# A change to a kernel

A Trainium2 kernel in raw Bass. Each change is traced through the code before it is run; then its result is given, and at the end why.

## The inputs

From the reference program:

~~~python
kernel_name = 'mk_sandwich_d1_jaxref_r8_140a74'
~~~

The reference program's inputs, by name, type and shape:

~~~text
L0_attn_x: float32 [2, 1024, 128]
L0_attn_wq: float32 [128, 1024]
L0_attn_wk_down: float32 [128, 64]
L0_attn_wv_down: float32 [128, 64]
L0_attn_wk_up: float32 [32, 128]
L0_attn_wv_up: float32 [32, 128]
L0_attn_wo: float32 [1024, 128]
L0_ffn_gate_weight: float32 [32, 128]
L0_ffn_gate_bias: float32 [32]
L0_ffn_w_gate: float32 [32, 128, 64]
L0_ffn_w_up: float32 [32, 128, 64]
L0_ffn_w_down: float32 [32, 64, 128]
L0_ffn_shared_w_gate: float32 [128, 64]
L0_ffn_shared_w_up: float32 [128, 64]
L0_ffn_shared_w_down: float32 [64, 128]
L0_ffn_anchor_w_gate: float32 [16, 128, 32]
L0_ffn_anchor_w_up: float32 [16, 128, 32]
L0_ffn_anchor_w_down: float32 [16, 32, 128]
~~~

## The kernel

This version passes the check below. Parts that the changes do not touch are left out, as marked.

~~~python
from contextlib import ExitStack
import concourse.bass as bass
from concourse import mybir
ACT = mybir.ActivationFunctionType
ALU = mybir.AluOpType
AX = mybir.AxisListType
F32 = mybir.dt.float32
F32R = mybir.dt.float32r
BF16 = mybir.dt.bfloat16
U32 = mybir.dt.uint32
P = 128
B, T, D = 2, 1024, 128
HEADS, GROUPS, HD, LAT = 8, 2, 128, 32
REP = HEADS // GROUPS
CH = 512
TPC = CH // P
CPB = T // CH
NCH = B * CPB
NT = B * T // P
SCALE = HD ** -0.5
EPS = 1e-5
QROWS = 3 * LAT
SHIFTS = 2
KROWS = QROWS + SHIFTS
MASK = -1e30
E, EI = 32, 64
L, LI = 16, 32
SI = 64
EG, ETOP, GTOP = 4, 6, 2
EPG = E // EG
ET, LT = E * EI // P, L * LI // P
MT = ET + LT + 1
SHARED = MT - 1
EQ, LQ = EI // ET, LI // LT
NU = NCH * MT
WROWS = 2 * E + L
ROUTED_SCALE, ANCHOR_ALPHA = 0.2, 0.1
BIG = 3.0e38
SENTINEL = 3.2e38
CHUNKS = [(b, c if b == 0 else CPB - 1 - c) for b in range(B) for c in range(CPB)]
CHUNK = [CPB * b + c for b, c in CHUNKS]
BLOCKS = [(b, c, g) for b, c in CHUNKS for g in range(GROUPS)]
NB = len(BLOCKS)
BANKS = 8
KTBUF = 4
ADDERS = ("POOL", "DVE")
SPLIT = (2, 3, 3, 3, 3, 3, 2, 2)
QRING = 3
HRING = 3
WSPLITS = [list(range(0, MT, 3)), list(range(0, MT, 3)), list(range(0, MT, 3))[::-1]]
OVER_K = 2 * CH // P
ROUTE = (("POOL", 90), ("DVE", 120), ("POOL", 25), ("DVE", 60), ("POOL", 65), ("DVE", 25), ("POOL", 145), ("DVE", 50), ("DVE", 90), ("DVE", 90),
         ("POOL", 230), ("DVE", 30), ("POOL", 25), ("DVE", 20), ("POOL", 40), ("ACT", 32), ("POOL", 40))
ROUTE_STEPS = len(ROUTE)
ROUTED = {k: n for n, k in enumerate(k for k in range(NU) if k % MT != SHARED)}
def kts(n):
    return TPC * (BLOCKS[n][1] + 1)
def first_col(n, kt):
    return P * max(0, kt - TPC * BLOCKS[n][1])
def pack(cols):
    return 4 if cols == P else 2 if cols == 2 * P else 1
def p1_steps(n):
    c = BLOCKS[n][1]
    out = []
    for i in range(TPC) if n else reversed(range(TPC)):
        own = pack(P * (i + 1))
        out += [("p1", n, i, j, 0, 1) for j in range(REP) if c]
        out += [("p1", n, i, j, c, own) for j in range(0, REP, own)]
    return out
def p1_cols(ev):
    _, n, i, j, h, wide = ev
    return CH if h < BLOCKS[n][1] else P * (i + 1)
def on_diagonal(n, kt):
    return kt >= TPC * BLOCKS[n][1]
def p2_steps(n):
    out = []
    for kt in range(kts(n)):
        at = first_col(n, kt)
        if on_diagonal(n, kt):
            out.append(("p2", n, kt, 0, REP, at, P))
            at += P
        if at < CH:
            w = CH // (CH - at)
            w = 4 if w == 4 else 2 if w == 2 else 1
            out += [("p2", n, kt, j, w, at, CH - at) for j in range(0, REP, w)]
    return out
def part_heads(n, part):
    return (SPLIT[n], REP) if part else (0, SPLIT[n])
def parts_of(ev):
    return {part for part in range(len(ADDERS)) if ev[3] < part_heads(ev[1], part)[1] and part_heads(ev[1], part)[0] < ev[3] + ev[4]}
def buffers():
    held, at, was = [None] * KTBUF, {}, {}
    turn = list(range(KTBUF))
    for n in range(NB):
        for kt in range(kts(n)):
            own = turn.pop(0)
            if kt == 0:
                first = own
            else:
                turn.append(own)
            at[n, kt], was[n, kt], held[own] = own, held[own], (n, kt)
        turn.append(first)
    name = {at[NB - 1, kt]: k for k, kt in enumerate((1, 2, 3, 0))}
    return {x: name[own] for x, own in at.items()}, was
WARM = 14
HOLD = 6
SECOND = 0.9
ROUTE_RANK = (5.5, 100, 121, 142)
ROUTE_PACE = (0.2, 0.8, 0.8, 0.8)
HOP = 10
PE_DEPTH = 17
DMA_TRIP = {"q_hi_dma": 330, "q_dma": 330, "k_hi_dma": 220, "k_dma": 220, "s_dma": 160, "x_load": 200, "load": 800, "store": 200, "tail_store": 200}
class Order:
    def __init__(self):
        self.steps = {}
        self.bank = {}
        self.before = {}
    def step(self, engine, ev, cost, rank, *after, bank=0, until=None):
        assert ev not in self.steps, ev
        self.steps[ev] = (engine, cost, rank, [a for a in after if a], bank, until)
    def settle(self):
        steps = self.steps
        left = {ev: len(set(s[3])) for ev, s in steps.items()}
        next_of = {}
        for ev, s in steps.items():
            for a in set(s[3]):
                next_of.setdefault(a, []).append(ev)
        end, lists = {}, {"PE": [], "DVE": [], "ACT": [], "POOL": [], "SP": [], "landing": []}
        free = dict.fromkeys(lists, 0)
        ready = {e: [] for e in lists}
        users = [None] * BANKS
        for ev in steps:
            if not left[ev]:
                ready[steps[ev][0]].append(ev)
        def banks_at(width):
            opens = []
            for b in range(0, BANKS, width):
                at = 0
                for u in users[b:b + width]:
                    gone = steps[u][5] if u else None
                    at = max(at, 0 if u is None else end[gone] + HOP if gone in end else 1 << 60)
                mate = users[b ^ 1]
                opens.append((at, width == 1 and (mate is None or steps[mate][5] in end), b))
            return opens
        while any(ready.values()):
            best = None
            for engine, found in ready.items():
                options = []
                for ev in found:
                    _, _, rank, after, width, _ = steps[ev]
                    at = max([free[engine]] + [end[a] + HOP for a in after if steps[a][0] != engine])
                    if width:
                        at = max(at, min(banks_at(width))[0])
                    options.append((at, rank, ev))
                if options:
                    soon = min(o[0] for o in options)
                    pick = min((o for o in options if o[0] <= soon), key=lambda o: o[1])
                    if best is None or pick[0] < best[0]:
                        best = pick
            at, _, ev = best
            assert at < 1 << 60, ev
            engine, cost, _, _, width, _ = steps[ev]
            if width:
                b = min((now > at, lone, now, b) for now, lone, b in banks_at(width))[3]
                self.bank[ev] = b
                self.before[ev] = [u for u in dict.fromkeys(users[b:b + width]) if u]
                users[b:b + width] = [ev] * width
            ready[engine].remove(ev)
            lists[engine].append(ev)
            free[engine] = at + cost
            end[ev] = at + cost + (PE_DEPTH if engine == "PE" else DMA_TRIP[ev[0]] if engine == "SP" else 0)
            for nx in next_of.get(ev, ()):
                left[nx] -= 1
                if not left[nx]:
                    ready[steps[nx][0]].append(nx)
        assert len(end) == len(steps), [ev for ev in steps if ev not in end][:9]
        self.ends = end
        return lists
def plan():
    o = Order()
    step = o.step
    def chunk_of(n):
        b, c, _ = BLOCKS[n]
        return CPB * b + c
    def leaves(user, parts=range(len(ADDERS))):
        if user is None:
            return []
        n, kt = user
        return [("pv", n, kt), *(("add", n, kt, part) for part in parts)] if kt else [("ones", n)]
    step("SP", ("x_load",), 320, 0)
    step("ACT", ("w_load",), 100, 0)
    step("landing", ("small_in",), 300, 0)
    step("landing", ("x_first",), 60, 0.1)
    step("landing", ("wq_landed",), 200, 0.2)
    step("landing", ("late_in",), 500, 0.3)
    step("PE", ("warm",), 560, 0, bank=1, until=("warm",))
    step("POOL", ("consts",), 220, 0)
    step("ACT", ("unit_rows",), 170, 0, ("w_load",))
    step("DVE", ("up_scale",), 15, 0.5, ("small_in",))
    step("POOL", ("wk3",), 80, 0.5, ("small_in",))
    step("DVE", ("wkv_split",), 55, 1.3, ("small_in",))
    step("PE", ("am",), 180, 1.05, ("wq_landed",), ("up_scale",), bank=1, until=("a_lo",))
    step("ACT", ("a3_hi",), 45, 1.05, ("am",))
    step("DVE", ("a3_lo",), 45, 1.05, ("a3_hi",))
    step("ACT", ("a_hi",), 38, 1.55, ("a3_lo",))
    step("DVE", ("a_lo",), 45, 1.55, ("a_hi",))
    step("DVE", ("gw_split",), 40, 4, ("small_in",))
    step("PE", ("am2",), 110, 1.78, ("late_in",), bank=1, until=("m_copy",))
    step("ACT", ("m_copy",), 45, 1.78, ("am2",))
    step("DVE", ("xn_mom", 0), 150, 1, ("x_first",))
    step("POOL", ("xn_rstd", 0), 110, 0, ("xn_mom", 0))
    step("DVE", ("xn_nrm0",), 75, 1, ("xn_rstd", 0))
    step("ACT", ("xn_nrm", 0), 75, 1, ("xn_rstd", 0))
    step("PE", ("xT", 0), 50, 1, ("xn_nrm", 0), ("xn_nrm0",), bank=1, until=("xT_lo", 0))
    step("PE", ("hold",), 130, 0.5, ("xT", 0), bank=1, until=("hold",))
    step("ACT", ("xT_hi", 0), 60, 1, ("xT", 0))
    step("DVE", ("xT_lo", 0), 69, 1, ("xT_hi", 0))
    step("PE", ("vproj", 0), 140, 2.3, ("xT_lo", 0), ("wkv_split",), bank=1, until=("v_copy", 0))
    step("ACT", ("v_copy", 0), 45, 2.3, ("vproj", 0))
    for g in range(GROUPS):
        rank = 1.85 if g else 0.7
        step("PE", ("k0", g), 70, rank, ("xT_lo", 0), ("wk3",), bank=1, until=("k0_lo", g))
        step("ACT", ("k0_hi", g), 60, rank, ("k0", g))
        step("DVE", ("k0_lo", g), 69, rank, ("k0_hi", g))
    for j in range(REP):
        rank = 0.75 + 0.02 * j
        step("PE", ("q0", j), 70, rank, ("xT_lo", 0), ("a3_lo",), bank=1, until=("q0_lo", j))
        step("ACT", ("q0_hi", j), 60, rank, ("q0", j))
        step("DVE", ("q0_lo", j), 69, rank, ("q0_hi", j))
    fed = {}
    for c in range(1, NCH):
        rank = 2.2 if c == 1 else c + 1.5
        step("DVE", ("xn_mom", c), 126, rank, ("late_in",), ("xn_nrm", c - 1), ("xT_lo", 0) if c == 1 else ("q0_lo", REP - 1))
        step("POOL", ("xn_rstd", c), 170, rank, ("xn_mom", c))
        step("ACT", ("xn_nrm", c), 165, rank, ("xn_rstd", c), ("xT", c - 1), c == 1 and ("q0_hi", REP - 1))
        step("PE", ("xT", c), 110, rank, ("xn_nrm", c), bank=1, until=("xT_lo", c))
        step("ACT", ("xT_hi", c), 60, rank, ("xT", c))
        step("DVE", ("xT_lo", c), 69, rank, ("xT_hi", c))
        step("PE", ("kproj", c), 70, rank, ("xT_lo", c), ("wkv_split",), bank=1, until=("k_lo", c))
        step("ACT", ("k_hi", c), 60, rank, ("kproj", c), fed.get(c - 1) and ("k_dma", c - 1))
        step("DVE", ("k_lo", c), 69, rank, ("k_hi", c), fed.get(c - 1) and ("k_dma", c - 1))
        step("SP", ("k_hi_dma", c), 120, rank, ("k_hi", c))
        step("SP", ("k_dma", c), 60, rank, ("k_lo", c), ("k_hi_dma", c))
        step("PE", ("vproj", c), 140, rank + 0.3, ("xT_lo", c), ("wkv_split",), bank=1, until=("v_copy", c))
        step("ACT", ("v_copy", c), 45, rank + 0.3, ("vproj", c))
        fed[c] = True
    for n in range(NB):
        b, c, g = BLOCKS[n]
        m = chunk_of(n)
        rank = n + 0.2 if n > 1 else SECOND
        if n:
            step("PE", ("proj", n), 70, rank, ("xT_lo", m), ("a_lo",), bank=1, until=("q_lo", n))
            step("ACT", ("q_hi", n), 60, rank, ("proj", n), n >= 2 and ("q_dma", n - 1))
            step("DVE", ("q_lo", n), 69, rank, ("q_hi", n), n >= 2 and ("q_dma", n - 1))
            step("SP", ("q_hi_dma", n), 130, rank, ("q_hi", n), n >= QRING and p2_steps(n - QRING)[-1])
            step("SP", ("q_dma", n), 60, rank, ("q_lo", n), ("q_hi_dma", n))
        ks = [("k_dma", CPB * b + cc) if CPB * b + cc else ("k0_lo", g) for cc in range(c + 1)]
        vs = [("v_copy", CPB * b + cc) for cc in range(c + 1)]
        steps = p1_steps(n)
        for x, ev in enumerate(steps):
            rank = n + 0.9 * x / len(steps) + 0.9
            _, _, i, j, h, wide = ev
            cols = p1_cols(ev)
            peak = ("max", *ev[1:])
            qs = [("q_dma", n)] if n else [("q0_lo", jj) for jj in range(j, j + wide)]
            step("PE", ev, wide * max(19, cols * 23 // CH) + 16 * (h == c), rank, *qs, *ks, ("consts",), bank=1, until=peak)
            step("DVE", peak, 15 + wide * cols * 104 // 1000, rank, ev, n >= 2 and ("nm_split", n - 2))
        step("DVE", ("nm_split", n), 45, n + 1, *[("max", *ev[1:]) for ev in steps], n >= 1 and ("shift", n - 1))
        step("PE", ("shift", n), 60, n + 1, ("nm_split", n), bank=1, until=("shift_copy", n))
        step("ACT", ("shift_copy", n), 60, n + 1, ("shift", n), n >= 2 and ("s_dma", n - 2))
        step("SP", ("s_dma", n), 60, n + 1, ("shift_copy", n))
        steps = p2_steps(n)
        for x, ev in enumerate(steps):
            _, _, kt, j, w, at, own = ev
            rank = n + 2 + x / len(steps)
            cols = CH - first_col(n, kt)
            masked = on_diagonal(n, kt) and at == first_col(n, kt)
            step("PE", ev, max(19, own * w * 23 // CH) + 25 * masked, rank, ("s_dma", n), b and ("unit_rows",), bank=1, until=("exp", *ev[1:]))
            step("ACT", ("exp", *ev[1:]), 22 + w * own * 80 // 1000, rank, ev, *leaves(WAS[n, kt]))
            if ev == [e for e in steps if e[2] == kt][-1]:
                exps = [("exp", *e[1:]) for e in steps if e[2] == kt]
                step("PE", ("pv", n, kt), 10 + cols * 17 // 100, rank - 0.2, *exps, *vs, kt and ("pv", n, kt - 1),
                     bank=0 if kt else 1, until=("yl", n))
                for part, engine in enumerate(ADDERS):
                    if kt:
                        j, end = part_heads(n, part)
                        cost = 18 + (end - j) * cols * 215 // 1000 if engine == "POOL" else 15 + (end - j) * cols * 105 // 1000
                        step(engine, ("add", n, kt, part), cost, rank - 0.1, ("pv", n, 0), *[e for e in exps if part in parts_of(e)], kt > 1 and ("add", n, kt - 1, part))
        step("PE", ("ones", n), 10 + CH * 17 // 100, n + 2.9, *(("add", n, kts(n) - 1, part) for part in range(len(ADDERS))), bank=1, until=("recip", n))
        step("DVE", ("recip", n), 170, n + 2, ("ones", n))
        step("DVE", ("yl", n), 70, n + 2, ("recip", n), ("pv", n, kts(n) - 1), n >= GROUPS and ("post_out", n // GROUPS - 1))
    for m in range(NCH):
        rank = GROUPS * m + 3.6
        prior = m >= 1
        step("PE", ("post_out", m), 190, rank, ("yl", GROUPS * m + 1), ("yl", GROUPS * m), bank=1, until=("post_nrm", m))
        step("DVE", ("post_mom", m), 126, rank, ("post_out", m))
        step("POOL", ("post_rstd", m), 170, rank, ("post_mom", m))
        step("ACT", ("post_nrm", m), 165, rank, ("post_rstd", m), prior and ("post_T", m - 1))
        step("POOL", ("post_add", m), 129, rank, ("post_nrm", m))
        rank, pace = ROUTE_RANK[m], ROUTE_PACE[m]
        step("DVE", ("post_mom2", m), 126, rank, ("post_add", m))
        step("POOL", ("post_rstd2", m), 170, rank, ("post_mom2", m))
        step("ACT", ("post_nrm2", m), 165, rank, ("post_rstd2", m))
        step("PE", ("post_T", m), 110, rank, ("post_nrm2", m), bank=1, until=("post_T_lo", m))
        step("ACT", ("post_T_hi", m), 60, rank, ("post_T", m), ("proj", GROUPS * m + 1), ("vproj", CHUNK[m]), ("kproj", CHUNK[m]) if CHUNK[m] else ("k0", GROUPS - 1))
        step("DVE", ("post_T_lo", m), 69, rank, ("post_T_hi", m))
        step("PE", ("post_logits", m), 130, rank, ("post_T_lo", m), ("gw_split",), bank=1, until=("post_tanh", m))
        step("ACT", ("post_tanh", m), 28, rank, ("post_logits", m), prior and ("route", m - 1, 0))
        for r in range(ROUTE_STEPS):
            step(ROUTE[r][0], ("route", m, r), ROUTE[r][1], rank + pace * r, ("route", m, r - 1) if r else ("post_tanh", m), r == 0 and ("tables",),
                 r == 10 and prior and ("post_cwT", m - 1))
        step("PE", ("post_cwT", m), 45, rank + pace * ROUTE_STEPS, ("route", m, ROUTE_STEPS - 1), bank=1, until=("cwT_copy", m))
        step("ACT", ("cwT_copy", m), 45, rank + pace * ROUTE_STEPS, ("post_cwT", m), prior and ("cwb", 0, m - 1), prior and ("cwb", 1, m - 1))
        for part in range(2):
            step("PE", ("cwb", part, m), 50, rank + pace * ROUTE_STEPS, ("cwT_copy", m), bank=1, until=("cwb_copy", part, m))
            step("ACT", ("cwb_copy", part, m), 60, rank + pace * ROUTE_STEPS, ("cwb", part, m),
                 m >= 2 and ("mul", MT * (m - 1) - 2))
    step("POOL", ("tables",), 600, 2.5, ("xn_rstd", 0))
    for a in range(3):
        step("SP", ("load", a), 200, 2, ("s_dma", 0) if a == 0 else ("wsplit", a - 1, WSPLITS[a - 1][-1]))
        for i, t in enumerate(WSPLITS[a]):
            before = i and ("wsplit", a, WSPLITS[a][i - 1])
            step("ACT", ("whi", a, t), 55, 3 + 2 * a + i / len(WSPLITS[a]), ("load", a), i and ("whi", a, WSPLITS[a][i - 1]), a == 2 and t < OVER_K and ("k_dma", NCH - 1))
            step("POOL", ("wsplit", a, t), 103, 3 + 2 * a + i / len(WSPLITS[a]), ("whi", a, t), before)
    def lies_over(row):
        return leaves((NB - 1, (1, 2, 3, 0)[row // REP]))
    for k in range(NU):
        m, t = divmod(k, MT)
        rank = 100 + k
        need = [("post_T_lo", m)] + ([("wsplit", 2, WSPLITS[2][-1])] if k == 0 else [])
        if t != SHARED:
            step("PE", ("g", k), 68, rank, *need, k >= 1 and (("g", k - 1) if (k - 1) % MT != SHARED else ("u", k - 1)), bank=1, until=("silu", k))
            step("ACT", ("silu", k), 60, rank, ("g", k), k >= HRING and ("h", k - HRING), *(lies_over(k) if k < HRING else []))
            step("POOL", ("mul", k), 130, rank, ("silu", k), *([("cwb_copy", 0, m), ("cwb_copy", 1, m)] if t == 0 else []))
            step("PE", ("u", k), 68, rank + 0.5, ("g", k), bank=1, until=("lo", k))
            step("DVE", ("h", k), 69, rank - 1, ("mul", k), ("u", k))
        else:
            step("PE", ("u", k), 68, rank, *need, ("g", k - 1), bank=1, until=("lo", k))
            step("ACT", ("silu", k), 60, rank, ("u", k), k >= HRING and ("h", k - HRING))
            step("DVE", ("h", k), 69, rank - 1, ("silu", k), ("u", k))
        step("ACT", ("hi", k), 60, rank - 2, ("h", k), k >= HRING and ("down", k - HRING), *(lies_over(HRING + k) if k < HRING else []))
        step("DVE", ("lo", k), 69, rank - 2, ("hi", k), *(lies_over(2 * HRING + k) if k < HRING else []))
        step("PE", ("down", k), 68, rank - 3, ("lo", k), k >= 1 and ("down", k - 1), bank=0 if t else 1, until=("fin_copy", m) if m < NCH - 1 else ("tail_copy", 1))
    for m in range(NCH - 1):
        rank = 100 + MT * m + MT + 1
        step("ACT", ("fin_copy", m), 60, 0, ("down", MT * m + MT - 1), m >= 1 and ("fin_T", m - 1))
        step("PE", ("fin_T", m), 110, rank, ("fin_copy", m), bank=1, until=("fin_nrm", m))
        step("DVE", ("fin_mom", m), 126, rank, ("fin_T", m))
        step("POOL", ("fin_rstd", m), 170, rank, ("fin_mom", m))
        step("ACT", ("fin_nrm", m), 165, rank, ("fin_rstd", m), ("xT", NCH - 1), m >= 1 and ("fin_add", m - 1))
        step("POOL", ("fin_add", m), 129, rank, ("fin_nrm", m))
        step("SP", ("store", m), 60, rank, ("fin_add", m))
    rank = 100 + NU + 1
    for half in range(2):
        step("ACT", ("tail_copy", half), 38, rank, ("down", NU - 1), ("fin_T", NCH - 2), half and ("tail_copy", 0))
        step("PE", ("tail_T", half), 27, rank, ("tail_copy", half), bank=1, until=("tail_center", half))
        step("DVE", ("tail_mom", half), 75, rank, ("tail_T", half), ("fin_mom", NCH - 2))
        step("POOL", ("tail_rstd", half), 40, rank, ("tail_mom", half))
        step("ACT", ("tail_center", half), 70, rank, ("tail_mom", half), ("fin_add", NCH - 2))
        step("DVE", ("tail_add", half), 55, rank, ("tail_center", half), ("tail_rstd", half))
        step("SP", ("tail_store", half), 60, rank, ("tail_add", half))
    return o, o.settle()
BUF, WAS = buffers()
PLACED, PLAN = plan()
BANK, BEFORE = PLACED.bank, PLACED.before
def count(engine, *kinds):
    return {ev: k + 1 for k, ev in enumerate(e for e in PLAN[engine] if e[0] in kinds)}
MISC = count("PE", "xT", "k0", "q0", "kproj", "vproj", "proj", "am", "am2", "shift", "post_out", "post_T", "post_logits", "post_cwT", "cwb", "fin_T")
SCORES = count("PE", "p1", "p2")
PV = count("PE", "pv")
ONES = count("PE", "ones")
G = count("PE", "g")
U = count("PE", "u")
DOWN = count("PE", "down")
HI = count("ACT", "xT_hi", "a3_hi", "a_hi", "k0_hi", "q0_hi", "k_hi", "q_hi", "post_T_hi")
NORMED = count("ACT", "xn_nrm", "post_nrm", "post_nrm2", "fin_nrm")
COPIED = count("ACT", "m_copy", "v_copy", "shift_copy", "cwT_copy", "cwb_copy", "post_tanh", "fin_copy")
EXP = count("ACT", "exp")
SILU = count("ACT", "silu")
H_HI = count("ACT", "hi")
LO = count("DVE", "xT_lo", "a3_lo", "a_lo", "k0_lo", "q0_lo", "k_lo", "q_lo", "post_T_lo")
MAX = count("DVE", "max")
MOM = count("DVE", "xn_mom", "post_mom", "post_mom2", "fin_mom")
H = count("DVE", "h")
H_LO = count("DVE", "lo")
RSTD = count("POOL", "xn_rstd", "post_rstd", "post_rstd2", "fin_rstd")
ADD = [{ev: k + 1 for k, ev in enumerate(e for e in PLAN[engine] if e[0] == "add" and e[3] == part)} for part, engine in enumerate(ADDERS)]
MUL = count("POOL", "mul")
W_HI = count("ACT", "whi")
LN = {ev: k for k, ev in enumerate(MOM)}
MOM_OF = {"xn_rstd": "xn_mom", "post_rstd": "post_mom", "post_rstd2": "post_mom2", "fin_rstd": "fin_mom",
          "xn_nrm": "xn_mom", "post_nrm": "post_mom", "post_nrm2": "post_mom2", "fin_nrm": "fin_mom"}
RSTD_OF = {"xn_nrm": "xn_rstd", "post_nrm": "post_rstd", "post_nrm2": "post_rstd2", "fin_nrm": "fin_rstd"}
def q_landed(n):
    return 16 * 3 * (n // QRING + (n % QRING > 0))
def build(nc, x, wq, small, wo, gate_bias, w_gate, w_up, w_down,
          shared_w_gate, shared_w_up, shared_w_down, anchor_w_gate, anchor_w_up, anchor_w_down, out):
    with ExitStack() as ctx:
        def sb(name, shape, dt=F32):
            return ctx.enter_context(nc.sbuf_tensor(name, shape, dt))
        def sem(name):
            return ctx.enter_context(nc.semaphore(name))
        x_sb = sb("x_sb", [P, NT, D])
        xT_hi = sb("xT_hi", [P, NT * P], F32R)
        xT_lo = sb("xT_lo", [P, NT * P], F32R)
        kst = sb("kst", [P, GROUPS, B * T], F32R)
        qst = sb("qst", [P, QRING, REP, CH], F32R)
        v_sb = sb("v_sb", [P, NT, GROUPS * LAT])
        q_hi = sb("q_hi", [P, CH], F32R)
        q_lo = sb("q_lo", [P, CH], F32R)
        ylat = sb("ylat", [P, GROUPS, CH])
        w_hi = sb("w_hi", [P, 2, MT, P], F32R)
        w_lo = sb("w_lo", [P, 2, MT, P], F32R)
        with nc.sbuf_tensor("k_hi", [GROUPS * LAT, CH], F32R) as k_hi, nc.sbuf_tensor("k_lo", [GROUPS * LAT, CH], F32R) as k_lo:
            pass
        wd_hi = sb("wd_hi", [P, MT, D], F32R)
        small_w = sb("small_w", [P, P + 3 * E])
        wkv_hi = sb("wkv_hi", [P, P], F32R)
        wkv_lo = sb("wkv_lo", [P, P], F32R)
        a_hi = sb("a_hi", [P, HEADS * LAT], F32R)
        a_lo = sb("a_lo", [P, HEADS * LAT], F32R)
        m_sb = sb("m_sb", [P, GROUPS, D])
        gwT_hi = sb("gwT_hi", [P, E], F32R)
        gwT_lo = sb("gwT_lo", [P, E], F32R)
        bias = sb("bias", [P, E])
        ident = sb("ident", [P, P])
        ident_bf = sb("ident_bf", [P, P], BF16)
        mask1 = sb("mask1", [P, P], BF16)
        mask2 = sb("mask2", [P, P], BF16)
        ones = sb("ones", [P, LAT])
        sel = sb("sel", [WROWS, 2, P], F32R)
        cwb = sb("cwb", [P, 2, 2, CH])
        anchor_lo = sb("anchor_lo", [P, L])
        lower = sb("lower", [P, EG, EG])
        half_power = sb("half_power", [P, 1])
        nmax_h = sb("nmax_h", [P, 2, TPC, REP, CPB])
        nmax = sb("nmax", [P, TPC, REP])
        nm2 = sb("nm2", [P, TPC, SHIFTS, REP], F32R)
        shift_rows = sb("shift_rows", [SHIFTS * REP, 2, CH], F32R)
        inverse = sb("inverse", [P, CH // LAT])
        rb = sb("rb", [P, CH])
        stats = sb("stats", [P, TPC, 6])
        mv = sb("mv", [P, len(MOM), TPC, 2])
        var_eps = sb("var_eps", [P, len(MOM), TPC])
        neg_mean = sb("neg_mean", [P, len(MOM), TPC])
        rstd = sb("rstd", [P, len(MOM), TPC])
        offset = sb("offset", [P, len(MOM), TPC])
        normed_x = sb("normed_x", [P, TPC, D])
        normed_p = sb("normed_p", [P, TPC, D])
        enx = sb("enx", [P, TPC, E])
        score = sb("score", [P, TPC, E])
        biased = sb("biased", [P, TPC, E])
        top_g = sb("top_g", [P, TPC, EG, 8])
        gscore = sb("gscore", [P, TPC, EG])
        above = sb("above", [P, TPC, EG, EG])
        ties = sb("ties", [P, TPC, EG, EG])
        rank = sb("rank", [P, TPC, EG])
        gtake = sb("gtake", [P, TPC, EG])
        gout = sb("gout", [P, TPC, EG])
        cand = sb("cand", [P, TPC, E + 2])
        cand_rep = sb("cand_rep", [P, TPC, E + 2])
        top8 = sb("top8", [P, TPC, 8])
        top_at = sb("top_at", [P, TPC, 8], U32)
        best = sb("best", [P, TPC])
        wsum = sb("wsum", [P, TPC])
        cw = sb("cw", [P, TPC, E])
        dist = sb("dist", [P, 2, TPC, L])
        tail_mv = sb("tail_mv", [P, TPC, 2])
        tail_var = sb("tail_var", [P, TPC])
        tail_neg = sb("tail_neg", [P, TPC])
        tail_rstd = sb("tail_rstd", [P, TPC])
        weights = sb("weights", [P, TPC, WROWS], F32R)
        cwT = sb("cwT", [WROWS, CH], F32R)
        with nc.sbuf_tensor("probs", [P, KTBUF, REP, CH], F32) as probs, nc.sbuf_tensor("raw", [P, MT * P], F32) as raw:
            pass
        silu = sb("silu", [P, HRING, CH])
        h_hi = sb("h_hi", [P, HRING, CH], F32R)
        h_lo = sb("h_lo", [P, HRING, CH], F32R)
        oT = sb("oT", [P, KTBUF * REP - 3 * HRING, CH])[:, 0, :]
        wd_lo = sb("wd_lo", [P, MT, P], F32R)
        wqT = raw[:, 0:HEADS * HD].rearrange("p (h d) -> p h d", d=D)
        wo_sb = raw[:, HEADS * HD:2 * HEADS * HD].rearrange("p (h d) -> p h d", d=D)
        wkv, smallT = small_w[:, 0:P], small_w[:, P:]
        a3_hi, a3_lo = (part[:, 0, 0:REP * QROWS] for part in (h_hi, h_lo))
        wk3_hi, wk3_lo = (part[:, 1, 0:GROUPS * QROWS] for part in (h_hi, h_lo))
        w_raw = raw[:, 0:MT * P].rearrange("p (t c) -> p t c", c=P)
        ps = ctx.enter_context(nc.psum_tensor("ps", [P, BANKS, CH], F32))
        def bank(ev):
            return ps[:, BANK[ev], :]
        def tiles(ap):
            return ap.rearrange("p (t d) -> p t d", d=D)
        def sums(m):
            return bank(("down", MT * m))
        def rows_left(engine, row):
            kt = (1, 2, 3, 0)[row // REP]
            engine.wait_ge(pv_done, PV["pv", NB - 1, kt])
            for part in range(len(ADDERS)):
                engine.wait_ge(added[part], ADD[part]["add", NB - 1, kt, part])
        def weight_tiles(a, t):
            if a == 0:
                return [(P, slice(t, min(MT, t + 3)))]
            return [(P, slice(t, min(SHARED, t + 3)))] + ([(SI, slice(SHARED, MT))] if a == 2 and t + 3 >= MT else [])
        def tail_tiles(half):
            return tiles(bank(("tail_T", half))[:, 0:CH // 2])
        def normed_of(ev):
            return normed_x if ev[0] in ("xn_nrm", "fin_nrm") else normed_p
        def rows_of(c):
            return x_sb[:, TPC * c:TPC * c + TPC, :]
        def cols_of(c):
            return slice(CH * c, CH * c + CH)
        x_in = [sem(f"x_in{c}") for c in range(NCH)]
        small_in = sem("small_in")
        wq_in = sem("wq_in")
        wo_in = sem("wo_in")
        bias_in = sem("bias_in")
        gu_w_in = sem("gu_w_in")
        down_w_in = sem("down_w_in")
        k_in = [sem(f"k_in{c}") for c in range(NCH)]
        q_in = [sem(f"q_in{r}") for r in range(QRING)]
        shift_in = [sem(f"shift_in{r}") for r in range(QRING)]
        y_stored = sem("y_stored")
        filled = sem("filled")
        identity = sem("identity")
        masks = sem("masks")
        tables = sem("tables")
        mom_ready = sem("mom_ready")
        rstd_ready = sem("rstd_ready")
        normed_ready = sem("normed_ready")
        wkv_ready = sem("wkv_ready")
        gw_ready = sem("gw_ready")
        var0_ready = sem("var0_ready")
        rstd0_ready = sem("rstd0_ready")
        up_scaled = sem("up_scaled")
        wk3_ready = sem("wk3_ready")
# ... lines 535 to 575 left out
            def load_inner(experts, anchors, *shared):
                sp.dma_start(w_raw[:, 0:ET, :], experts.rearrange("p (t c) -> p t c", c=P)).then_inc(gu_w_in, 16)
                sp.dma_start(w_raw[:, ET:ET + LT, :], anchors.rearrange("p (t c) -> p t c", c=P)).then_inc(gu_w_in, 16)
                for r, part in enumerate(shared):
                    sp.dma_start(w_raw[:, SHARED, SI * r:SI * r + SI], part).then_inc(gu_w_in, 16)
# ... lines 581 to 638 left out
        def _(pool):
            links = [0]
            def link(ins):
                links[0] += 1
                ins.then_inc(pool_link, 1)
                pool.wait_ge(pool_link, links[0])
# ... lines 645 to 647 left out
            pool.wait_ge(filled, 2)
            for ev in PLAN["POOL"]:
                kind = ev[0]
                if ev == ("xn_rstd", 0):
# ... lines 652 to 727 left out
                elif kind == "route":
# ... lines 729 to 766 left out
                    last.then_inc(route_done, 1)
                elif kind == "mul":
                    k = ev[1]
                    m, t = divmod(k, MT)
                    pool.wait_ge(silu_ready, SILU["silu", k])
                    if t == 0:
                        pool.wait_ge(copied, max(COPIED["cwb_copy", part, m] for part in range(2)))
                    nc.gpsimd.tensor_tensor(silu[:, k % HRING, :], silu[:, k % HRING, :], cwb[:, m % 2, t // ET, :], ALU.mult).then_inc(scaled_ready, 1)
        @block.scalar
        def _(act):
            for ev in PLAN["ACT"]:
# ... lines 778 to 895 left out
                elif kind == "cwT_copy":
# ... lines 897 to 900 left out
                    nc.scalar.activation(cwT[:], bank(("post_cwT", m))[0:WROWS], ACT.Copy).then_inc(copied, 1)
                elif kind == "cwb_copy":
                    _, part, m = ev
                    act.wait_ge(misc_full, MISC["cwb", part, m])
                    if m >= 2:
                        act.wait_ge(scaled_ready, MUL["mul", MT * (m - 1) - 2])
                    nc.scalar.activation(cwb[:, m % 2, part, :], bank(("cwb", part, m)), ACT.Copy, scale=(1.0, ANCHOR_ALPHA)[part]).then_inc(copied, 1)
                elif kind == "silu":
                    k = ev[1]
                    if k >= HRING:
# ... lines 911 to 913 left out
                    if k in ROUTED:
                        act.wait_ge(g_full, G["g", k])
                        nc.scalar.activation(silu[:, k % HRING, :], bank(("g", k)), ACT.Silu).then_inc(silu_ready, 1)
                    else:
                        act.wait_ge(u_full, U["u", k])
                        nc.scalar.activation(silu[0:SI, k % HRING, :], bank(("u", k))[SI:P], ACT.Silu).then_inc(silu_ready, 1)
                elif kind == "hi":
                    k = ev[1]
# ... lines 922 to 949 left out
        def _(dve):
            links = [0]
            def link(ins):
                links[0] += 1
                ins.then_inc(vec_link, 1)
                dve.wait_ge(vec_link, links[0])
            def moments(ev, src):
                k = LN[ev]
                if MOM[ev] > 1:
                    dve.wait_ge(mom_ready, MOM[ev] - 1)
                for t in range(TPC):
                    last = nc.vector.bn_stats(stats[:, t, :], src[:, t, :])
                link(last)
                for t in range(TPC):
                    last = nc.vector.bn_aggr(mv[:, k, t, :], stats[:, t, :])
                last.then_inc(mom_ready, 1)
            def halves(dst_hi, dst_lo, src):
                link(nc.vector.tensor_copy(dst_hi, src))
                return nc.vector.tensor_tensor(dst_lo, src, dst_hi.bitcast(F32), ALU.subtract)
# ... lines 969 to 971 left out
            for ev in PLAN["DVE"]:
# ... lines 973 to 1105 left out
                elif kind == "h":
                    k = ev[1]
                    rows = P if k in ROUTED else SI
                    if k in ROUTED:
                        dve.wait_ge(scaled_ready, MUL["mul", k])
                        dve.wait_ge(u_full, U["u", k])
                    else:
                        dve.wait_ge(silu_ready, SILU["silu", k])
                    up = bank(("u", k))[0:rows]
                    nc.vector.tensor_tensor(up, silu[0:rows, k % HRING, :], up, ALU.mult).then_inc(h_ready, 1)
                elif kind == "lo":
                    k = ev[1]
# ... lines 1118 to 1145 left out
        def _(pe):
            def bank_turn(ev):
                for user in BEFORE[ev]:
# ... lines 1149 to 1173 left out
                    elif kind == "cwb":
                        pe.wait_ge(copied, COPIED["cwb_copy", *user[1:]])
                    elif kind == "post_out":
                        pe.wait_ge(normed_ready, NORMED["post_nrm", user[1]])
# ... lines 1178 to 1187 left out
                    elif kind == "g":
                        pe.wait_ge(silu_ready, SILU["silu", user[1]])
                    else:
                        pe.wait_ge(h_lo_ready, H_LO["lo", user[1]])
            def three(dst, lhs, rhs):
                nc.tensor.matmul(dst, lhs[0], rhs[0], start=True, stop=False)
                nc.tensor.matmul(dst, lhs[0], rhs[1], start=False, stop=False)
                return nc.tensor.matmul(dst, lhs[1], rhs[0], start=False, stop=True)
# ... lines 1196 to 1403 left out
_NAMES = ["attn_x", "attn_wq", "small", "attn_wo", "ffn_gate_bias",
          "ffn_w_gate", "ffn_w_up", "ffn_w_down", "ffn_shared_w_gate", "ffn_shared_w_up", "ffn_shared_w_down", "ffn_anchor_w_gate",
          "ffn_anchor_w_up", "ffn_anchor_w_down"]
_SMALL = ["attn_wk_down", "attn_wv_down", "attn_wk_up", "attn_wv_up", "ffn_gate_weight"]
def kernel(**inputs):
# ... lines 1409 to 1411 left out
    def inner(w, q):
        n, d, i = w.shape
        return w.reshape(n, d, i // q, q).transpose(1, 2, 0, 3).reshape(d, n * i)
    def outer(w, q):
        n, i, d = w.shape
        return w.reshape(n, i // q, q, d).transpose(0, 2, 1, 3).reshape(n * q, i // q * d)
# ... lines 1418 to 1436 left out
    for name in _NAMES:
        a = np.ascontiguousarray(given[name])
        arrays[f"in_{name}"] = a
        args.append(nc.dram_tensor(f"in_{name}", a.shape, mybir.dt.from_np(a.dtype), kind="ExternalInput").ap())
    args.append(nc.dram_tensor("result", (B, T, D), F32, kind="ExternalOutput").ap())
# ... lines 1442 to 1445 left out
~~~

## The check

Each version is built for the chip and then run in the instruction-level simulator with its race detector on. The run must end, and the outputs must be finite and agree with the reference within bounds. A version can fail by a data race, a semaphore race, a deadlock, NaN or inf, wrong values, a read of memory that it has not written, or a refusal by the build. The simulator fills memory that was never written with NaN and refuses most reads of bytes that still belong to an earlier tile.

## Change 1, to the kernel above

~~~diff
--- before.py
+++ after.py
@@ -106,7 +106,7 @@
 HOLD = 6
 SECOND = 0.9
 ROUTE_RANK = (5.5, 100, 121, 142)
-ROUTE_PACE = (0.2, 0.8, 0.8, 0.8)
+ROUTE_PACE = (0.3, 1.2, 1.2, 1.2)
 HOP = 10
 PE_DEPTH = 17
 DMA_TRIP = {"q_hi_dma": 330, "q_dma": 330, "k_hi_dma": 220, "k_dma": 220, "s_dma": 160, "x_load": 200, "load": 800, "store": 200, "tail_store": 200}
~~~

### Trace

1. The diff has one hunk. `ROUTE_PACE` changes from `(0.2, 0.8, 0.8, 0.8)` to `(0.3, 1.2, 1.2, 1.2)`. It is read in `plan()` as `rank, pace = ROUTE_RANK[m], ROUTE_PACE[m]`. It moves the ranks of `route`, `post_cwT`, `cwT_copy`, `cwb` and `cwb_copy`. No tile, shape or operand changes. The list order, `BANK`, `BEFORE` and the semaphore counts derived from them may change.

2. New ranks follow, with ET = 32*64/128 = 16, LT = 16*32/128 = 4 and MT = 21.
   - m=0: route steps run from 5.5 to 10.3, and `cwb` sits at 10.6 (was 8.9).
   - m=1: 100 to 119.2, `cwb` 120.4 (was 113.6).
   - m=2: 121 to 140.2, `cwb` 141.4 (was 134.6).
   - m=3: 142 to 161.2, `cwb` 162.4 (was 155.6).

   The first `mul` of chunks 1, 2 and 3 has rank 121, 142 and 163. Each `cwb` therefore keeps a lower rank than its first reader.

3. Can a later `cwb` make a `mul` read old weights? The plan gives `mul` at t == 0 the edges `("cwb_copy", 0, m), ("cwb_copy", 1, m)`. The Pool code has `pool.wait_ge(copied, max(COPIED["cwb_copy", part, m] for part in range(2)))`. `COPIED` is recounted from the new ACT list, so a late copy costs time and the wait still covers it.

4. Can `cwb_copy` overwrite a half still in use? For m=2 it writes `cwb[:, 0]`, last read by chunk 0. MT*(1)-2 = 19, and k=20 is SHARED with no `mul`, so 19 is the last reader. For m=3 the index is 40, and 41 is SHARED. `act.wait_ge(scaled_ready, MUL["mul", MT * (m - 1) - 2])` closes both. For m=0 and m=1 no earlier user exists.

5. Can the new ranks close a cycle? `settle` places a step only when all its predecessors are placed. Its assertions `assert at < 1 << 60, ev` and `assert len(end) == len(steps)` catch a plan stuck on banks. Bank pressure: `down` with t == 0 holds one bank per chunk, and the remaining users each take one. `post_cwT` leaves at `cwT_copy`, and `cwb` at its copy. Both release steps are ACT steps with no dependence on later PE work except `mul` 19 or 40, which precede chunk m in the `down` chain. A stuck plan looks unlikely, though the full simulation is too long to complete by hand.

6. Do banks remain protected after a different assignment? `self.before[ev]` records every displaced user. `bank_turn` is partly left out, but its printed branches for `cwb`, `post_out` and `g`, and the final one for `H_LO`, use `COPIED`, `NORMED`, `SILU` and `H_LO` by event name. These follow the plan, whichever bank is chosen. The Trainium skill's PSUM page requires guarding by bank and quadrant, and one whole-bank user at a time meets that.

7. `cwT` is one buffer. The plan orders `cwT_copy` after both `cwb` of m-1. `weights` is guarded at r == 10 by `("post_cwT", m - 1)`. `enx` is guarded by `post_tanh` following `("route", m - 1, 0)`. These edges do not depend on pace.

8. Can route m overtake route m-1? The printed edges for `("route", m, 0)` are `post_tanh` and `tables`; none names `("route", m - 1, 16)`. Scratch such as `score`, `biased` and `cand` is single. Order across chunks thus rests partly on ranks. Under the change the highest route rank of each chunk stays below the next chunk's start: 10.3 < 100, 119.2 < 121, 140.2 < 142.

9. Ranks decide only among options at the earliest time, so an idle engine could still take a later chunk's step. The chain before `route(m, 0)` is long: `post_mom2` 126, `post_rstd2` 170, `post_nrm2` 165, `post_T` 110, the split 129, `post_logits` 130, then tanh. It uses the same DVE and POOL at worse rank. Whether route m-1 finishes first cannot be settled by rank alone. The route bodies and their waits are left out (lines 729 to 766), so a fault there is not shown.

10. Does `mv` indexing survive reordering of moments? `LN` gives each event its own column from `MOM`, and `if MOM[ev] > 1: dve.wait_ge(mom_ready, MOM[ev] - 1)` protects `stats`. `RSTD` is also recounted.

11. SBUF is unchanged and no new operand appears. The riskiest access is route scratch between neighbouring chunks; its rank order still holds, but no printed edge closes it absolutely. The refilled `cwb` is closed by the `scaled_ready` wait. The printed lines show no certain fault, so the forecast is a pass with a different schedule. The remaining risk is a race in the route scratch.

Verdict before the run: it passes the check (chance of passing: 66 in 100).

### Result

The version read memory that it had not written, or went out of bounds.

~~~text
RuntimeError: Attempt to read data for sbuf tensor cwb (id: 35) accessed memory that's uninitialized
~~~

## Trying a fix

The message names `cwb`, id 35, read before being written. The only printed reader is `mul`, and only at `t == 0` does it take the `cwb_copy` edges in the plan and the `copied` wait on Pool. A `mul` at t = 1 or 2 depends only on its `silu`; HRING = 3 leaves those two free of h at t = 0. The new `ROUTE_PACE` delays `cwb` from rank 8.9 to 10.6 for m=0 and from 113.6 to 120.4 for m=1. Likely `settle` now lists such a `mul` on Pool before the guarded one, so it reads a never-written half. The repair here keeps each chunk's muls in order; that also makes `MUL["mul", MT * (m - 1) - 2]` mark its last reader. Since waiting muls keep `u` banks occupied, the chunk's first `g` should also follow both copies.

~~~diff
--- before.py
+++ after.py
@@ -328,9 +328,9 @@
         m, t = divmod(k, MT)
         rank = 100 + k
-        need = [("post_T_lo", m)] + ([("wsplit", 2, WSPLITS[2][-1])] if k == 0 else [])
+        need = [("post_T_lo", m)] + ([("wsplit", 2, WSPLITS[2][-1])] if k == 0 else []) + ([("cwb_copy", part, m) for part in range(2)] if t == 0 else [])
         if t != SHARED:
             step("PE", ("g", k), 68, rank, *need, k >= 1 and (("g", k - 1) if (k - 1) % MT != SHARED else ("u", k - 1)), bank=1, until=("silu", k))
             step("ACT", ("silu", k), 60, rank, ("g", k), k >= HRING and ("h", k - HRING), *(lies_over(k) if k < HRING else []))
-            step("POOL", ("mul", k), 130, rank, ("silu", k), *([("cwb_copy", 0, m), ("cwb_copy", 1, m)] if t == 0 else []))
+            step("POOL", ("mul", k), 130, rank, ("silu", k), *([("cwb_copy", 0, m), ("cwb_copy", 1, m)] if t == 0 else [("mul", k - 1)]))
             step("PE", ("u", k), 68, rank + 0.5, ("g", k), bank=1, until=("lo", k))
             step("DVE", ("h", k), 69, rank - 1, ("mul", k), ("u", k))
~~~

Every later `mul` of a chunk now follows the `t == 0` one in Pool's list, behind its wait for both copies. The `g` edge closes no cycle: `cwb_copy` of chunk m needs nothing of that chunk's expert work, and it keeps those `g` and `u` steps from filling all eight banks first. Counts are recounted from the lists. The remaining risk is that the new order exposes an unguarded reuse in left-out code, such as the route scratch; a pass is likelier. Chance of passing: 76 in 100.

The patched version passed the check.

The pass is consistent with the cause but does not show which chunk or which `mul` read early; the patched version was not run on a chip. The `("mul", k - 1)` edge cures the fault. The two copy edges on the first `g` are more order than the read needs. They give up planning that `g` ahead of the copies. Pool's `if t == 0:` wait could be mended instead, with copy edges for all muls. That would cover the early read, but it would not order the muls before the one that `cwb_copy` waits for.

## Why change 1 failed

The deciding rule comes from the code: on its own engine, a wait taken once covers only what that engine lists after it. Before the change the schedule alone protected these lines, because earlier copies let the muls come out in a safe order. A chip would be harmed too: ScalarE and Pool are ordered only by semaphores, as the Trainium skill's overview states, and the early read has no wait that covers the copy.

The trace in hindsight. Step 3 went wrong. It quoted the wait for `mul` at t == 0 and concluded that "the wait still covers it", which assumed that this `mul` is the first of its chunk on Pool.

The ranks in step 2 are correct, but 120.4 < 121 does not set the order of the copy and the muls. Step 9 stated correctly that ranks decide only among the earliest options, but applied this to the route scratch alone.

Step 4 called 19 "the last reader" of chunk 0. It is the highest routed index, yet without a chain `mul` 18 could follow `mul` 19 in the list, so the `scaled_ready` wait need not cover every reader. The edge that the patched version adds between muls closes that second gap too; no run shows it. Step 11 repeated the claim that this wait closes the refilled `cwb`, and it named the route scratch as the riskiest access when the unguarded read was of `cwb`.

To carry over. When ranks or costs of a generated schedule change, check each wait issued only for the first item of a group: either an explicit edge must keep the other items behind that one on its engine, because rank does not, or each item must take a wait that covers it. Check likewise that a wait on the "last" item really follows all the others.
